# A change to a kernel

A Trainium2 kernel in raw Bass. Each change is traced through the code before it is run; then its result is given, and at the end why.

## The inputs

From the reference program:

~~~python
kernel_name = 'mk_vit_tower_postln_d4_tok_img768_r4_2fa9ba'
~~~

The reference program's inputs, by name, type and shape:

~~~text
x: float32 [64, 3, 96, 96]
L0_tok_W_proj: float32 [192, 768]
L0_tok_b_proj: float32 [192]
L0_attn_W_up: float32 [192, 576]
L0_attn_conv_w: float32 [288, 1, 4]
L0_attn_conv_b: float32 [288]
L0_attn_Wq: float32 [288, 288]
L0_attn_Wk: float32 [288, 288]
L0_attn_Wv: float32 [288, 288]
L0_attn_Wi: float32 [864, 8]
L0_attn_bi: float32 [8]
L0_attn_Wf: float32 [864, 8]
L0_attn_bf: float32 [8]
L0_attn_norm_w: float32 [288]
L0_attn_skip: float32 []
L0_attn_W_down: float32 [288, 192]
L0_ffn_w_in: float32 [1024, 192]
L0_ffn_g_in: float32 [192]
L0_ffn_w_out: float32 [192, 512]
L0_ffn_g_out: float32 [512]
L1_attn_w_qkv: float32 [576, 192]
L1_attn_b_qkv: float32 [576]
L1_attn_w_proj: float32 [192, 192]
L1_attn_b_proj: float32 [192]
L1_attn_projection: float32 [64, 16]
L1_ffn_ln1_g: float32 [192]
L1_ffn_ln1_b: float32 [192]
L1_ffn_qkv_w: float32 [192, 576]
L1_ffn_qkv_b: float32 [576]
L1_ffn_proj_w: float32 [192, 192]
L1_ffn_proj_b: float32 [192]
L1_ffn_ln2_g: float32 [192]
L1_ffn_ln2_b: float32 [192]
L1_ffn_gate_w: float32 [192, 8]
L1_ffn_w1: float32 [8, 192, 768]
L1_ffn_b1: float32 [8, 768]
L1_ffn_w2: float32 [8, 768, 192]
L1_ffn_b2: float32 [8, 192]
L2_attn_W_mem: float32 [192, 204]
L2_attn_conv_k: float32 [4, 1, 204]
L2_attn_W_q: float32 [192, 768]
L2_attn_theta_d_raw: float32 [1, 1, 12, 16, 4]
L2_attn_decay_slopes: float32 [12]
L2_attn_score_scale: float32 [12]
L2_attn_tanh_scale: float32 [12]
L2_attn_W_re: float32 [12, 16, 96]
L2_attn_W_im: float32 [12, 16, 96]
L2_attn_norm_scale: float32 [1, 1, 12, 16]
L2_attn_gate_W: float32 [192, 12]
L2_attn_gate_b: float32 [12]
L2_attn_skip_down_W: float32 [192, 48]
L2_attn_skip_up_W: float32 [48, 1152]
L2_attn_highway_scale: float32 [1, 1, 12, 1]
L2_attn_out_W: float32 [576, 192]
L2_ffn_gate_w: float32 [16, 192]
L2_ffn_shared_wg: float32 [2, 192, 768]
L2_ffn_shared_wu: float32 [2, 192, 768]
L2_ffn_shared_wd: float32 [2, 768, 192]
L2_ffn_wg: float32 [16, 192, 768]
L2_ffn_wu: float32 [16, 192, 768]
L2_ffn_wd: float32 [16, 768, 192]
L3_attn_w_in: float32 [576, 192]
L3_attn_w_out: float32 [192, 192]
L3_ffn_router_w: float32 [192, 8]
L3_ffn_wi: float32 [8, 192, 768]
L3_ffn_wo: float32 [8, 768, 192]
~~~

## The kernel

This version passes the check below. Parts that the changes do not touch are left out, as marked.

~~~python
from contextlib import ExitStack
import concourse.bass as bass
from concourse import mybir
F32 = mybir.dt.float32
BF16 = mybir.dt.bfloat16
ALU = mybir.AluOpType
ACT = mybir.ActivationFunctionType
AX = mybir.AxisListType.X
AXY = mybir.AxisListType.XY
D = 192
CH = 96
IMG = 36
# ... lines 13 to 15 left out
NP = NT // G
C = G * T
# ... lines 18 to 20 left out
BLOCK = 128
MAXB = 51
TOK = 64 * IMG
DEPTH = (TOK + BLOCK - 1) // BLOCK
WAY = 4
FF = 512
LAST = D + 2
# ... lines 28 to 37 left out
    def then(self, ins, sem=None):
# ... lines 39 to 52 left out
        self.psum, self.bank, self.cst = cst.get("psum"), 0, cst
        self.own, self.before = [], cst.get("semaphores", [])
# ... lines 55 to 177 left out
        ins = make(L.u)
# ... lines 179 to 217 left out
        py = S.ps([128, 4, 512])
# ... lines 219 to 251 left out
def clear_rows(sp, cst, half):
    shelves = cst["xs"].rearrange("(a p) n -> p a n", p=BLOCK)[:, half * 8 * DEPTH:(half + 1) * 8 * DEPTH + half]
    sp.dma_start(shelves, cst["zeros"][:].unsqueeze(1).broadcast_to([128, 8 * DEPTH + half, LAST])).then_inc(cst["clean"], 16)
def weights_mlstm(S, A):
    NH, DH, INNER, MC = 8, 36, 288, 3
# ... lines 257 to 298 left out
def stage_mlstm(nc, A, h, cst):
    NH, DH, INNER, MC = 8, 36, 288, 3
    QS = DH ** -0.5
    ident = cst["ident"]
    with Stage(nc, "ml", cst) as S:
# ... lines 304 to 307 left out
        wgx = S.sb("wgx", [128, 2, 128])
        wuv = S.sb("wuv", [128, 2, INNER])
        hT = S.sb("hT", [128, 2, 2, C])
# ... lines 311 to 313 left out
        xs = S.sb("xs", [128, MC, C])
# ... lines 315 to 331 left out
        bank = lambda b: S.psum[:, b, :]
        (s_w, s_fix, s_mean, s_wv, p_wuv, s_wuv, p_wg, c_wgm, p_wgx, s_gate, p_A, c_A, p_up, c_xm, c_z, c_conv, c_xs, c_sz, c_sk, g_y,
         p_v, c_v, g_f, g_e, g_l, g_line, g_i, g_m, g_t, g_r, p_q, c_q, p_k, c_k, p_t, c_thr, p_d, c_e, p_s, c_c,
         p_o, n_sum, c_sq, n_line, n_var, n_ln, n_root, c_hn, p_hn, y_line, c_y, p_y, c_add) = S.sems(
            *("w fix mean wv p_wuv wuv p_wg c_wgm p_wgx gate p_A c_A p_up c_xm c_z c_conv c_xs c_sz c_sk g_y "
              "p_v c_v g_f g_e g_l g_line g_i g_m g_t g_r p_q c_q p_k c_k p_t c_thr p_d c_e p_s c_c "
              "p_o n_sum c_sq n_line n_var n_ln n_root c_hn p_hn y_line c_y p_y c_add").split())
        def cols(u):
            return slice(u * T, u * T + T)
        def pair(b, n, rows=128):
            return bank(b)[0:rows, 0:n * C].rearrange("p (m n) -> p m n", n=C)
        def heads(b):
            return S.psum[0:T, b:b + G, 0:NH * 37].rearrange("p u (h n) -> p u h n", n=37)
        with nc.Block() as block:
            @block.sync
            def _(sp):
                S.arrived(sp, s_w)
                S.clear_before(sp)
                clear_rows(sp, cst, 0)
            @block.gpsimd
            def _(pool):
                def products(p):
                    pool.wait_ge(c_xs, MC * (p + 1))
                    pool.wait_ge(c_sz, p + 1)
                    if p >= 2:
                        pool.wait_ge(c_y, p - 1)
                    pool.tensor_tensor(scale[:, p % 2], sz[:], nw[:].unsqueeze(2).broadcast_to([128, MC, C]), ALU.mult)
                    pool.wait_ge(c_sk, p + 1)
                    pool.tensor_tensor(shift[:, p % 2], shift[:, p % 2], sz[:], ALU.mult).then_inc(g_y, 1)
                F = Chain(pool, s_fix)
                F.then(pool.memset(vs[:], 1.0))
                bits.constants(pool)
                for p in range(NP):
                    products(p)
                    if p in (5, 9):
                        rest.power(pool, p // 5 if p == 9 else 0)
                rest.power(pool, 2)
            @block.tensor
            def _(pe):
                def turn(p):
                    if p:
                        pe.wait_ge(c_v, p)
                    for k in range(2):
                        for u in range(G):
                            o = k * C + u * T
                            ins = pe.transpose(bank(0)[:, o:o + T], h[:, 2 * p + u, 64 * k:64 * k + 128], ident[0:T, 0:T])
                    ins.then_inc(p_A, 1)
                def up(p):
                    pe.wait_ge(c_A, p + 1)
                    if p:
                        pe.wait_ge(c_v, p)
                    def out(m):
                        b, half = ((0, 0), (0, 1), (1, 0), (2, 0), (4, 0), (4, 1))[m]
                        return bank(b)[:, half * C:half * C + C]
                    for m in range(2 * MC):
                        if p and m == 4:
                            pe.wait_ge(c_q, 2 * p - 1)
                            pe.wait_ge(g_i, p)
                        side = m in (2, 4, 5)
                        pe.matmul(out(m), wup[:, side, m * 128:(m + 1) * 128], hT[:, p % 2, side, :],
                                  start=m not in (1, 5), stop=False, skip_group_check=True)
                    for pair_of in ((0, 2), (1, 4), (3, 5)):
                        for side, m in enumerate(pair_of):
                            r = slice(64 - 64 * side, 128 - 64 * side)
                            ins = pe.matmul(out(m), wup[r, 1 - side, m * 128:(m + 1) * 128], hT[r, p % 2, 1 - side, :],
                                            start=False, stop=True, skip_group_check=True)
                            if m in (1, 2, 5):
                                ins.then_inc(p_up, 1)
                def values(p):
                    pe.wait_ge(c_xm, 2 * p + 2)
                    pe.wait_ge(c_z, 2 * p + 1)
                    for u in range(G):
                        if p:
                            pe.wait_ge(c_e, 4 * (p - 1) + u + 1)
                        pe.matmul(bank(u)[0:T, 0:INNER], hT[:, p % 2, u, cols(u)], wuv[:, u, :], start=True, stop=False)
                    for u in range(G):
                        r = slice(64 - 64 * u, 128 - 64 * u)
                        ins = pe.matmul(bank(u)[0:T, 0:INNER], hT[r, p % 2, 1 - u, cols(u)], wuv[r, 1 - u, :], start=False, stop=True)
                    ins.then_inc(p_v, 1)
                def project(p, w, b0, done, gate):
                    def out(m):
                        return bank(b0 + m // 2)[:, m % 2 * C:m % 2 * C + C]
# ... lines 414 to 430 stand in the diff
                    project(p, wq, 4, p_q, True)
                def keys(p):
                    if p:
                        pe.wait_ge(c_c, 4 * p)
                    project(p, wk, 6, p_k, False)
                def thresholds(p):
                    pe.wait_ge(g_t, p + 1)
                    for u in range(G):
                        ins = pe.transpose(bank(3)[0:T, u * NH:u * NH + NH], gf[:, 5, cols(u)], ident[0:NH, 0:NH])
                    ins.then_inc(p_t, 1)
                def scores(p):
                    pe.wait_ge(g_r, p + 1)
                    pe.wait_ge(g_m, 2 * p + 2)
                    pe.wait_ge(c_q, 2 * p + 2)
                    pe.wait_ge(c_k, 2 * p + 2)
                    pe.wait_ge(c_thr, p + 1)
                    if p:
                        pe.wait_ge(c_add, p)
                    if p == 4:
                        pe.wait_ge(bits.scaled, 1)
                    for u in range(G):
                        for a in range(2):
                            if p + 1 < NP:
                                pe.wait_ge(*((c_xm, 2 * p + 3 + a) if u == 0 else (c_z, 2 * p + 4)))
                            r = slice(64 * a, 64 * a + 64)
                            pe.matmul(bank(4 * u + a)[0:T, 0:4 * T], left[r, cols(u)], right[r, u].rearrange("p j n -> p (j n)"),
                                      start=True, stop=True).then_inc(p_d, 1)
                        if u == 0 and p + 1 < NP:
                            pe.wait_ge(c_z, 2 * p + 3)
                        for j in range(4):
                            for a in range(2):
                                r = slice(64 * a, 64 * a + 64)
                                ins = pe.matmul(bank(4 * u + 2 + a)[0:T, j * T:j * T + T], kT[r, j, cols(u)], qT[r, j, cols(u)],
# ... lines 464 to 469 stand in the diff
                            pe.wait_ge(c_c, 4 * p + 2 * u + a + 1)
                            if a == 0:
                                pe.wait_ge(c_c, 4 * p + 2)
                            for j in range(4):
# ... lines 474 to 480 stand in the diff
                        for m in range(MC):
                            at = (0, 128, INNER - 128)[m]
                            ins = pe.transpose(bank(2 + u)[:, m * T:m * T + T],
                                               hn[:, u].rearrange("p h n -> p (h n)")[:, at:at + 128], ident[0:T, 0:T])
                    ins.then_inc(p_hn, 1)
                def output(p):
                    pe.wait_ge(c_y, p + 1)
                    if p + 1 < NP:
                        pe.wait_ge(c_q, 2 * p + 4)
                    for u in range(G):
                        for k in range(MC):
                            r = slice(96 if k == MC - 1 else 0, 128)
                            ins = pe.matmul(bank(5)[0:T, u * D:u * D + D], y[r, k, cols(u)], wd[r, k, :], start=(k == 0), stop=(k == MC - 1))
                    ins.then_inc(p_y, 1)
                turn(0)
                pe.wait_ge(s_w, 1)
                up(0)
                for m in range(MC):
                    to = min((m + 1) * 128, INNER)
                    for k in range(8):
                        wT, w = (wqT, wgq) if k < 4 else (wkT, wgk)
                        pe.matmul(bank(3)[0:to - m * 128, m * 128:m * 128 + 128], wT[:, k % 4, m * 128:to], w[:, k % 4, :],
                                  start=(k == 0), stop=(k == 7))
                    for k in range(MC):
                        ins = pe.matmul(bank(5)[0:CH, m * 128:m * 128 + 128], wvT[:, k, m * CH:(m + 1) * CH], wgv[:, k, :],
                                        start=(k == 0), stop=(k == MC - 1))
                ins.then_inc(p_wg, 1)
                pe.wait_ge(s_wv, 1)
                for c in range(2):
                    for m in range(MC):
                        ins = pe.matmul(bank(6 + c)[:, 0:INNER], wupT[:, m, 64 * c:64 * c + 128], wv[:, m, :], start=(m == 0), stop=(m == MC - 1),
                                        skip_group_check=True)
                ins.then_inc(p_wuv, 1)
                pe.wait_ge(s_wuv, 1)
                values(0)
                pe.wait_ge(c_wgm, 1)
                for c in range(2):
                    for m in range(MC):
                        ins = pe.matmul(bank(6 + c)[:, INNER:INNER + 128], wupT[:, m, 64 * c:64 * c + 128], wgm[:, m, :],
                                        start=(m == 0), stop=(m == MC - 1))
# ... lines 521 to 526 stand in the diff
                up(1)
                for p in range(NP):
                    more = p + 1 < NP
                    scores(p)
                    if more:
                        values(p + 1)
# ... lines 533 to 541 stand in the diff
                    if p == 3:
                        pe.wait_ge(c_k, 2 * p + 4)
                        bits.totals(pe)
                    if more:
                        thresholds(p + 1)
                    if p + 2 < NP:
                        up(p + 2)
            @block.scalar
            def _(act):
                def turned(p):
                    act.wait_ge(p_A, p + 1)
                    act.copy(hT[:, p % 2], pair(0, 2)).then_inc(c_A, 1)
                def raised(p):
                    act.wait_ge(p_up, 3 * p + 2)
                    act.copy(xm[:, 0:2], pair(0, 2)).then_inc(c_xm, 1)
                    act.copy(xm[:, 2], bank(1)[:, 0:C]).then_inc(c_xm, 1)
                    act.wait_ge(p_up, 3 * p + 3)
                    act.copy(zr[:, 0], bank(2)[:, 0:C]).then_inc(c_z, 1)
                    act.copy(zr[:, 1:3], pair(4, 2)).then_inc(c_z, 1)
                def silu(p):
                    if p:
                        act.wait_ge(g_y, p)
                    for m in range(MC):
                        act.wait_ge(c_conv, MC * p + m + 1)
                        act.activation(xs[:, m], xc[:, m], ACT.Silu).then_inc(c_xs, 1)
                    act.wait_ge(c_z, 2 * p + 2)
                    act.activation(sz[:], zr[:], ACT.Silu).then_inc(c_sz, 1)
                    act.wait_ge(c_xs, MC * (p + 1))
                    if p >= 2:
                        act.wait_ge(c_y, p - 1)
                    act.activation(shift[:, p % 2], xs[:], ACT.Copy, scale=skip[:, 0:1]).then_inc(c_sk, 1)
                def decays(p):
                    for u in range(G):
                        for a in range(2):
                            i = 2 * u + a
                            act.wait_ge(p_d, 4 * p + i + 1)
                            if p:
                                act.wait_ge(c_c, 4 * (p - 1) + i + 1)
                            act.activation(dd[:, u, a], bank(4 * u + a)[0:T, 0:4 * T], ACT.Exp).then_inc(c_e, 1)
                def squares(p):
                    act.wait_ge(n_sum, p + 1)
                    act.activation(sq[:], heads(2)[:, :, :, 0:DH], ACT.Square).then_inc(c_sq, 1)
                def roots(p):
                    act.wait_ge(n_var, p + 1)
                    act.activation(sm[:, 4], sm[:, 3], ACT.Ln).then_inc(n_ln, 1)
                    act.wait_ge(n_ln, p + 1)
                    act.activation(sm[:, 4], sm[:, 4], ACT.Exp, scale=-0.5).then_inc(n_root, 1)
                def gates(p):
                    act.wait_ge(g_f, p + 1)
                    act.activation(gf[:, 1], gf[:, 1], ACT.Exp, scale=-1.0).then_inc(g_e, 1)
                    act.wait_ge(g_e, p + 1)
                    act.activation(gf[:, 1], gf[:, 1], ACT.Ln, bias=1.0).then_inc(g_l, 1)
                def queries(p):
                    act.wait_ge(g_i, p + 1)
                    for i in range(2):
                        act.wait_ge(p_q, 2 * p + i + 1)
                        act.copy(qT[:, 2 * i:2 * i + 2], pair(4 + i, 2, 128)).then_inc(c_q, 1)
                def thresholds(p):
                    act.wait_ge(p_t, p + 1)
                    if p:
                        act.wait_ge(n_var, p)
                    act.activation(thr[:].rearrange("p u h -> p (u h)"), bank(3)[0:T, 0:G * NH], ACT.Exp).then_inc(c_thr, 1)
                def spread_peaks(p):
                    act.wait_ge(g_m, 2 * p + 2)
                    for j in range(4):
                        ins = act.activation(right[:, :, j, :], gm[:].rearrange("p (u n) -> p u n", u=G), ACT.Identity, scale=pick[:, j:j + 1])
                    ins.then_inc(g_r, 1)
                turned(0)
                raised(0)
                silu(0)
                turned(1)
                act.preload_act_table_set(EXP_LN)
                gates(0)
                queries(0)
                spread_peaks(0)
                thresholds(0)
                raised(1)
                for p in range(NP):
                    more = p + 1 < NP
                    decays(p)
# ... lines 622 to 641 left out
            def _(dve):
# ... lines 643 to 659 left out
                def values(p):
                    dve.wait_ge(p_v, p + 1)
                    if p >= 2:
                        dve.wait_ge(p_o, p - 1)
# ... lines 664 to 686 left out
                def weigh(p):
                    for u in range(G):
                        dve.wait_ge(p_s, 2 * p + u + 1)
                        for a in range(2):
                            dve.wait_ge(c_e, 4 * p + 2 * u + a + 1)
                            dve.scalar_tensor_tensor(cc[:, u, a], bank(4 * u + 2 + a)[0:T, 0:4 * T], QS, dd[:, u, a],
                                                     ALU.mult, ALU.mult).then_inc(c_c, 1)
                def variances(p):
                    dve.wait_ge(p_o, p + 1)
# ... lines 696 to 755 left out
                dve.tensor_copy(wgx[:], S.psum[:, 6:8, INNER:INNER + 128]).then_inc(s_gate, 1)
# ... lines 757 to 807 left out
        self.bufs, self.bank, self.K = cst["ahead"]["bf"], S.psum[:, 7, :], None
# ... lines 809 to 871 left out
        bank = lambda b: S.psum[:, b, :]
# ... lines 873 to 1163 left out
    def __init__(self, S, h, groups, mv=None):
# ... lines 1165 to 1200 left out
def stage_performer(nc, A, h, cst):
    NH, DH, GR, M = 12, 16, 3, 64
    ident, same = cst["ident"], cst["same"]
    with Stage(nc, "pf", cst) as S:
        (wqk, wv, wo, proj) = cst["ahead"]["pf"]
        hT = S.sb("hT", [CH + 1, 2, 2, C])
# ... lines 1207 to 1216 left out
        bank = lambda b: S.psum[:, b, :]
        PO, BX, BY = 5, 6, 7
        (s_w, s_fix, s_half, p_A, c_A, p_q, c_q, p_k, c_k, p_v, c_v, p_fq, c_fq, p_fk, c_rl, c_fk, p_a, c_a,
         p_o, c_rd, c_o, p_y, c_y) = S.sems(
            *"w fix half p_A c_A p_q c_q p_k c_k p_v c_v p_fq c_fq p_fk c_rl c_fk p_a c_a p_o c_rd c_o p_y c_y".split())
        def cols(u):
            return slice(u * T, u * T + T)
        with nc.Block() as block:
# ... lines 1225 to 1231 left out
            def _(pool):
                F = Chain(pool, s_fix)
                F.then(pool.memset(hT[CH:CH + 1], 1.0))
# ... lines 1235 to 1240 left out
            def _(pe):
# ... lines 1242 to 1249 left out
                def project(p, b, m0):
                    for m in range(2):
                        for k in range(2):
                            n = CH + k
                            ins = pe.matmul(bank(b)[0:CH, m * C:m * C + C], wqk[0:n, k, (m0 + m) * CH:(m0 + m + 1) * CH],
                                            hT[0:n, p % 2, k, :], start=(k == 0), stop=(k == 1))
# ... lines 1256 to 1265 left out
                def values(p):
                    pe.wait_ge(c_q, p + 1)
                    for u in range(G):
                        for k in range(2):
                            n = CH + k
                            ins = pe.matmul(bank(BY)[0:T, u * D:u * D + D], hT[0:n, p % 2, k, cols(u)], wv[0:n, k, :],
                                            start=(k == 0), stop=(k == 1))
                    ins.then_inc(p_v, 1)
                def features(p, x, done):
                    for m in range(2):
                        for j in range(GR):
                            r = slice(32 * j, 32 * j + 32)
                            ins = pe.matmul(bank(j)[:, m * C:m * C + C], proj[r, :], x[r, m, :], start=(m == 0), stop=True,
                                            skip_group_check=True)
# ... lines 1280 to 1289 left out
                def products(t):
# ... lines 1291 to 1295 left out
                    for m in range(2):
                        for j in range(GR):
                            for e in range(2):
                                r = slice(64 * e, 64 * e + 64)
                                ins = pe.matmul(bank(2 * m + e)[0:T, j * T:j * T + T], fk[r, p % 2, j, m, cols(u)],
                                                fq[r, p % 2, j, m, cols(u)], start=(j == 0), stop=True, skip_group_check=True)
                        ins.then_inc(p_a, 1)
                def attend(t):
# ... lines 1304 to 1307 left out
                    for i in range(4):
                        pe.wait_ge(c_a, 4 * t + i + 1)
                        m, e = i // 2, i % 2
                        for total in range(2):
                            o = 2 * T * total + m * T
                            for j in range(GR):
                                w = half[:, e, :] if total else vz[:, p % 2, u, 3 * m + j, e, :]
                                ins = pe.matmul(bank(PO)[32 * j:32 * j + 32, o:o + T], w, aa[:, t % 2, i, j, :],
                                                start=(i == 0 and total == 0), stop=(e == 1), skip_group_check=True)
                    ins.then_inc(p_o, 1)
# ... lines 1318 to 1358 left out
            def _(act):
                def turned(p):
# ... lines 1361 to 1363 left out
                    act.copy(hT[0:CH, p % 2], bank(BX)[0:CH, 0:2 * C].rearrange("p (k n) -> p k n", k=2)).then_inc(c_A, 1)
# ... lines 1365 to 1374 left out
                def values(p):
                    act.wait_ge(p_v, p + 1)
                    if p >= 2:
                        act.wait_ge(p_o, 2 * (p - 1))
# ... lines 1379 to 1409 left out
            def _(dve):
# ... lines 1411 to 1417 left out
                def masked(t):
                    if t >= 2:
                        dve.wait_ge(p_o, t - 1)
# ... lines 1421 to 1424 left out
                def shares(t):
                    p, u = t // G, t % G
                    dve.wait_ge(p_o, t + 1)
# ... lines 1428 to 1473 left out
        ins = dve.bn_stats(self.st[:, t, :], self.src[:, t, :])
# ... lines 1475 to 1506 left out
def stage_attention(nc, A, h, cst):
    NH, DH, GR = 12, 16, 3
    ident, smask, side = cst["ident"], cst["smask"], cst["side"]
    with Stage(nc, "at", cst) as S:
# ... lines 1511 to 1513 left out
        hT = S.sb("hT", [CH + 1, 2, 2, C])
# ... lines 1515 to 1525 left out
        after = Rest(S, side, [(0, 8), (8, 16), (16, 20), (20, 22)], cst["mv"])
        bank = lambda b: S.psum[:, b, :]
        SC, TR, PO, BX, BY = (0, 1, 2), (3, 4), 5, 6, 7
        (s_w, s_fix, s_ready, s_line, s_var, s_root, s_r2, s_xn, p_A, c_A, p_q, c_q, p_k, c_k, p_v, c_v, p_s, c_mx, c_sub, c_e,
         p_t, c_t, p_o, c_rd, c_o, p_y, c_y) = S.sems(
            *"w fix ready line var root r2 xn p_A c_A p_q c_q p_k c_k p_v c_v p_s c_mx c_sub c_e p_t c_t p_o c_rd c_o p_y c_y".split())
        def cols(u):
            return slice(u * T, u * T + T)
        with nc.Block() as block:
# ... lines 1535 to 1539 left out
            def _(pool):
# ... lines 1541 to 1543 left out
                F.then(pool.memset(hT[CH:CH + 1], 1.0))
# ... lines 1545 to 1554 left out
            def _(pe):
# ... lines 1556 to 1566 left out
                def project(p, b, w, m, m0):
                    for k in range(2):
                        n = CH + k
                        ins = pe.matmul(bank(b)[0:CH, m * C:m * C + C], w[0:n, k, (m0 + m) * CH:(m0 + m + 1) * CH],
                                        hT[0:n, p % 2, k, :], start=(k == 0), stop=(k == 1))
# ... lines 1572 to 1585 left out
                def values(p):
                    pe.wait_ge(c_q, p + 1)
                    for u in range(G):
                        for k in range(2):
                            n = CH + k
                            ins = pe.matmul(bank(BY)[0:T, u * D:u * D + D], hT[0:n, p % 2, k, cols(u)], wv[0:n, k, :],
                                            start=(k == 0), stop=(k == 1))
                    ins.then_inc(p_v, 1)
                def scores(t):
# ... lines 1595 to 1597 left out
                    for j in range(GR):
                        if t:
                            pe.wait_ge(c_sub, GR * (t - 1) + j + 1)
                        pe.matmul(bank(SC[j])[0:T, 0:4 * T], identb[:], maskb[:], start=True, stop=False, skip_group_check=True)
                    for m in range(2):
                        for e in range(2):
                            for j in range(GR):
                                r = slice(32 * j, 32 * j + 32)
                                o = (2 * m + e) * T
                                ins = pe.matmul(bank(SC[j])[0:T, o:o + T], q[r, p % 2, m, cols(u)], kz[r, p % 2, m, e, cols(u)],
                                                start=False, stop=True, skip_group_check=True)
                    ins.then_inc(p_s, 1)
                def transposes(t, which):
                    pe.wait_ge(c_e, GR * t + GR)
# ... lines 1612 to 1617 left out
                def attend(t):
# ... lines 1619 to 1622 left out
                    for i in range(4):
                        pe.wait_ge(c_t, 4 * t + i + 1)
                        m, e = i // 2, i % 2
                        for total in range(2):
                            o = 2 * T * total + m * T
                            for j in range(GR):
                                w = half[:, e, :] if total else vz[:, p % 2, u, 3 * m + j, e, :]
                                ins = pe.matmul(bank(PO)[32 * j:32 * j + 32, o:o + T], w, pT[:, t % 2, i, j, :],
                                                start=(i == 0 and total == 0), stop=(e == 1), skip_group_check=True)
                    ins.then_inc(p_o, 1)
# ... lines 1633 to 1681 left out
            def _(act):
                def turned(p):
                    act.wait_ge(p_A, p + 1)
                    for k in range(2):
                        ins = act.activation(hT[0:CH, p % 2, k, :], bank(BX)[0:CH, k * C:k * C + C], ACT.Identity,
# ... lines 1687 to 1700 left out
                def turned_p(t, which):
                    for i in which:
                        act.wait_ge(p_t, 4 * t + i + 1)
                        if t >= 2:
                            act.wait_ge(p_o, t - 1)
                        act.copy(pT[:, t % 2, i], bank(TR[i % 2])[0:T, 0:GR * T].rearrange("p (j n) -> p j n", j=GR)).then_inc(c_t, 1)
                def exps(t):
                    for j in range(GR):
                        act.wait_ge(c_sub, GR * t + j + 1)
                        act.activation(pp[:, t % 2, j], pp[:, t % 2, j], ACT.Exp).then_inc(c_e, 1)
# ... lines 1711 to 1732 left out
            def _(dve):
# ... lines 1734 to 1750 left out
                def shares(t):
                    p, u = t // G, t % G
                    dve.wait_ge(p_o, t + 1)
# ... lines 1754 to 1816 left out
def send_rows(pool, cst, rows, TOP, tiles):
    for t in tiles:
        n = own(t)
        for c in range(TOP):
            at = bass.IndirectOffsetOnAxis(ap=cst["spots"][0:n, t, c:c + 1], axis=0)
            pool.indirect_dma_start(out=cst["xs"], out_offset=at, in_=rows[0:n, t, :], in_offset=None).then_inc(cst["sent"], 16)
# ... lines 1823 to 1851 left out
def make_route(kind):
# ... lines 1853 to 1856 left out
    def stage_route(nc, A, h, cst):
# ... lines 1858 to 1863 left out
        with Stage(nc, "rt_" + kind, cst) as S:
# ... lines 1865 to 1867 left out
            hT = S.sb("hT", [128, 2, 2, C])
# ... lines 1869 to 1873 left out
            both = S.sb("both", [T, NT, E]) if TOP == 2 else chose[:, :, 0]
# ... lines 1875 to 1885 left out
            (s_z, p_T, c_T, p_l, c_lo, c_m, p_m, c_slot, v, c_all, p_n, c_nb, p_e, c_d, c_e) = S.sems(
                *"z p_T c_T p_l c_lo c_m p_m c_slot v c_all p_n c_nb p_e c_d c_e".split())
            def turned(p):
                if kind == "swiglu":
                    return xT[:, :, p * C:(p + 1) * C]
                return hT[:, p % 2]
            with nc.Block() as block:
# ... lines 1893 to 1904 left out
                def _(pe):
# ... lines 1906 to 1915 left out
                    def logits(p):
# ... lines 1917 to 1921 left out
                        for u in range(G):
                            o, cols = (2 * p + u - groups[g][0]) * E, slice(u * T, (u + 1) * T)
# ... lines 1924 to 1952 left out
                def powers(act, g):
                    a, b = groups[g]
                    act.wait_ge(c_d, g + 1)
                    act.activation(lo[:, a:b, 0:E], lo[:, a:b, 0:E], ACT.Exp).then_inc(c_e, 1)
                @block.scalar
                def _(act):
# ... lines 1959 to 1973 left out
                    if gelu:
                        act.wait_ge(c_d, 1)
                        act.activation(sc[:, 1, :], sc[:, 0, :], ACT.Exp).then_inc(c_e, 1)
# ... lines 1977 to 1980 left out
                def _(dve):
# ... lines 1982 to 1986 left out
                    def sums(p):
                        at = slice(2 * p, 2 * p + 2)
# ... lines 1989 to 2012 left out
                    def place_rows(g):
                        a, b = groups[g]
                        n = b - a
                        if not gelu:
                            dve.wait_ge(c_e, g + 1)
# ... lines 2018 to 2050 left out
                    if gelu:
                        dve.wait_ge(c_e, 1)
# ... lines 2053 to 2124 left out
def make_blocks(kind):
# ... lines 2126 to 2137 left out
    def stage_blocks(nc, A, h, cst):
        ident, owner, place = cst["ident"], cst["owner"], cst["place"]
        shelves = cst["xs"].rearrange("(b p) n -> b p n", p=BLOCK)
# ... lines 2141 to 2144 left out
        with Stage(nc, "bl_" + kind, cst) as S:
# ... lines 2146 to 2171 left out
            s_all, s_w2, p_T, c_T, s_up, s_silu, s_hid, s_dn, c_y, c_line, c_var, g_root, c_z, c_to = S.sems(
# ... lines 2173 to 2179 left out
            with nc.Block() as block:
# ... lines 2181 to 2212 left out
                def _(pool):
# ... lines 2214 to 2217 left out
                    def scatter(n):
                        x, k = n % KY, n % KT
                        pool.wait_ge(c_z if last else c_y, n + 1)
# ... lines 2221 to 2237 left out
                def _(pe):
# ... lines 2239 to 2248 left out
                    def rise_wide(n):
# ... lines 2250 to 2252 left out
                        for j in range(HALF):
# ... lines 2254 to 2257 left out
                            for i, pair in enumerate(tiles_of_half(j)):
                                for side, (part, m) in enumerate(pair):
                                    o = part * HID + m * 128
                                    pe.matmul(up_tile(n, j, i, side), w[:, o:o + 128], xt[:, n % 2, side, :],
                                              start=(i == 0), stop=False, skip_group_check=True)
                    def rise_narrow(n):
                        w = w1[:, n % DEEP]
                        for j in range(HALF):
                            for i in range(3):
                                o = UP + (3 * j + i) * 128
                                for side in range(2):
                                    r = slice(64 - 64 * side, 128 - 64 * side)
                                    ins = pe.matmul(up_tile(n, j, i, side), w[r, o:o + 128], xt[r, n % 2, 1 - side, :],
                                                    start=False, stop=True, skip_group_check=True)
# ... lines 2272 to 2333 left out
                def _(dve):
# ... lines 2335 to 2390 left out
                    def level(n):
                        x = n % KEPT
                        dve.wait_ge(g_root, n + 1)
                        dve.tensor_scalar(y[:, x], y[:, x], mv[:, x, 0:1], rt[:, x:x + 1], ALU.subtract, ALU.mult).then_inc(c_z, 1)
# ... lines 2395 to 2428 left out
def stage_shared(nc, A, h, cst):
# ... lines 2430 to 2435 left out
    wg, iota, before, ones, upto, steps = [cst[k] for k in ("wgswiglu", "iota", "earlier", "ones", "upto", "steps")]
    with Stage(nc, "shared", cst) as S:
# ... lines 2438 to 2447 left out
        both = S.sb("both", [T, NT, E])
# ... lines 2449 to 2460 left out
        s_up, s_silu, s_hid, s_dn, s_acc, p_T, c_TA, c_TD, s_line, c_lo, c_m, c_slot, c_all, c_nb, c_d, c_e = S.sems(
            *"up silu hid dn acc p_T c_TA c_TD line c_lo c_m c_slot c_all c_nb c_d c_e".split())
# ... lines 2463 to 2470 left out
        with nc.Block() as block:
# ... lines 2472 to 2488 left out
            def _(pe):
# ... lines 2490 to 2497 left out
                def rise(n):
                    x, cols = n // NC, slice(n % NC * W, n % NC * W + W)
# ... lines 2500 to 2502 left out
                    for j in range(3):
                        if n:
                            pe.wait_ge(s_hid, (n - 1) * 3 + j + 1)
                        for i in range(2):
                            for part in range(2):
                                o = part * HID + (2 * j + i) * 128
                                pe.matmul(up[j][:, part * 2 + i, :], w[:, o:o + 128], xT[:, part, cols],
                                          start=(i == 0), stop=False, skip_group_check=True)
                    for j in range(3):
                        for i in range(2):
                            m = 2 * HID + (2 * j + i) * 128
                            for part in range(2):
                                r = slice(64 - 64 * part, 128 - 64 * part)
                                ins = pe.matmul(up[j][:, part * 2 + i, :], w[r, m:m + 128], xT[r, 1 - part, cols],
                                                start=False, stop=True, skip_group_check=True)
                        ins.then_inc(s_up, 1)
                def logits(p, n):
                    for u in range(G):
                        cols = slice(p * C + u * T, p * C + u * T + T)
                        for k in range(2):
                            pe.matmul(spare(n, 0, T, ASK + u * E, ASK + u * E + E), xT[:, k, cols], wg[:, k, :],
                                      start=(k == 0), stop=(k == 1), skip_group_check=True)
                def ranks(p, n):
                    pe.wait_ge(c_m, p + 1)
                    got = spare(n, 1, T, RANK, RANK + 2 * E)
                    pe.matmul(got, before[:], both[:, 2 * p:2 * p + 2], start=True, stop=False, skip_group_check=True)
                    pe.matmul(got, ones[:], base[:, 2 * p:2 * p + 2], start=False, stop=True, skip_group_check=True)
                def fall(n):
# ... lines 2531 to 2539 left out
                    if n == COUNT:
                        pe.wait_ge(c_all, 1)
                        pe.matmul(spare(n, 0, E, ASK, ASK + 1), base[:, NT, :], ones[:, 0:1], start=True, stop=True, skip_group_check=True)
                    if n == BASES:
                        pe.wait_ge(c_nb, 1)
                        pe.matmul(spare(n, 0, 128, ASK, ASK + 3 * E), nbT[:], upto[0:E, :, 0:E], start=True, stop=True, skip_group_check=True)
                    pe.wait_ge(s_hid, n * 3 + 3)
                    for u in range(G):
                        for k in range(KC):
                            ins = pe.matmul(dn[:, b, u, 0:D], hid[:, b, k, u * BLOCK:(u + 1) * BLOCK], w2[x][:, k, :],
                                            start=(k == 0), stop=(k == KC - 1), skip_group_check=True)
# ... lines 2551 to 2561 left out
            def _(act):
# ... lines 2563 to 2565 left out
                for n in range(N * NC):
# ... lines 2567 to 2571 left out
                    if n == GATES:
                        act.wait_ge(c_d, 1)
                        act.activation(lo[:], lo[:], ACT.Exp).then_inc(c_e, 1)
            @block.vector
            def _(dve):
# ... lines 2577 to 2639 left out
                def gates_found():
                    dve.wait_ge(c_e, 1)
# ... lines 2642 to 2675 left out
def weights_spectral(S, A):
# ... lines 2677 to 2698 left out
    gate = A["sp_wg"].rearrange("(k p) n -> p k n", p=CH)
    return bufs, [
        (wm[:], A["sp_wm"].rearrange("(k p) n -> p k n", p=CH)), (ck[:], bcast(A["sp_ck"], CH)), (ssc[:], bcast(A["sp_ss"], CH)),
        (wj[0:CH, 0, :, NM:ND], gate), (wj[CH:CH + 1, 0, 1, :], A["sp_gb"]),
# ... lines 2703 to 2709 left out
class SpectralWeights:
# ... lines 2711 to 2722 left out
    def step(self, dve, i):
# ... lines 2724 to 2769 left out
        elif i < self.STEPS:
            (r, g), v = ((64, 0), (0, 1))[(i - 11) // 2], (i - 11) % 2
            rows = slice(r, r + LAT)
# ... lines 2773 to 2775 left out
def stage_spectral(nc, A, h, cst):
# ... lines 2777 to 2781 left out
    with Stage(nc, "sp", cst) as S:
# ... lines 2783 to 2801 left out
        bank = lambda b: S.psum[:, b, :]
        banks = lambda b: S.psum[0:T, b:b + 2, 0:HF]
        (s_fix, p_A, c_A, g_s, p_z, c_z, z_line, c_th, c_lp, c_pw, c_tanh, p_x, c_x,
         p_q, c_q, g_phi, g_kw, v_kv, c_abs, c_sin, c_cos, v_cx, p_cs, c_mul, c_cs, g_add, f_line, v_ov, p_oT, c_oT,
         p_yg, c_sg, p_yv, c_yv, p_y, c_y) = S.sems(
            *("fix p_A c_A g_s p_z c_z z_line c_th c_lp c_pw c_tanh p_x c_x "
              "p_q c_q g_phi g_kw v_kv c_abs c_sin c_cos v_cx p_cs c_mul c_cs g_add f_line v_ov p_oT c_oT "
              "p_yg c_sg p_yv c_yv p_y c_y").split())
        def cols(u):
            return slice(u * T, u * T + T)
# ... lines 2812 to 2815 left out
        with nc.Block() as block:
# ... lines 2817 to 2880 left out
            def _(pe):
# ... lines 2882 to 2890 left out
                def keys(p):
# ... lines 2892 to 2894 left out
                    for u in range(G):
                        for s in range(4):
                            for k in range(2):
                                n = CH + 1 if (s, k) == (0, 1) else CH
                                w = NM if s else ND
                                ins = pe.matmul(bank(0)[0:T, u * ND:u * ND + w], hs[0:n, p % 2, s, k, cols(u)], wj[0:n, s, k, 0:w],
                                                start=(s == 0 and k == 0), stop=(s == 3 and k == 1), skip_group_check=True)
# ... lines 2902 to 2934 left out
                def turn_back(p):
                    pe.wait_ge(v_ov, p + 1)
                    pe.wait_ge(c_mul, 4 * p + 4)
                    if p + 1 < NP:
                        pe.wait_ge(c_z, p + 2)
                    for u in range(G):
                        for i in range(3):
                            ins = pe.transpose(bank((7, 0)[u])[:, i * T:i * T + T],
                                               ov[:, u, 4 * i:4 * i + 4].rearrange("p h r n -> p (h r n)"), ident[0:T, 0:T])
                    ins.then_inc(p_oT, 1)
# ... lines 2945 to 2974 left out
                for p in range(NP):
# ... lines 2976 to 2983 left out
                    turn_back(p)
# ... lines 2985 to 2992 left out
            def _(act):
# ... lines 2994 to 2998 left out
                def keys(p):
# ... lines 3000 to 3002 left out
                    act.copy(zs[:], bank(0)[0:T, 0:G * ND].rearrange("p (u n) -> p u n", u=G)).then_inc(c_z, 1)
# ... lines 3004 to 3078 left out
            def _(dve):
# ... lines 3080 to 3084 left out
                def keys(p):
                    dve.wait_ge(c_z, p + 1)
# ... lines 3087 to 3185 left out
def stage_quantised(nc, A, h, cst):
    NH, DH, GR, HT = 12, 16, 3, NT * T
    ident, side = cst["ident"], cst["side"]
    hT = cst["xT"][0:CH]
    with Stage(nc, "qa", cst) as S:
# ... lines 3191 to 3225 left out
        bank = lambda b: S.psum[:, b, :]
        (s_w, s_fix, s_line, s_max, p_mx, v_top, p_all, s_ready, s_tm, p_A, c_A, p_q, c_q, p_k, c_k, p_v, c_v, a_z, c_z, g_line, g_v, p_s, c_s,
         c_int, v_mx, g_sub, c_exp, v_sum, v_rp, p_vb, c_vb0, c_vb1, g_p0, g_p1, a_r, p_t, c_t0, c_t1, p_o, c_o, a_h, g_h,
         a_c, c_cT, p_y, c_y, a_y, v_y, g_r, s_st, a_root, a_n, a_q, c_b, p_T, v_h, v_nr) = S.sems(
            *("w fix line max p_mx v_top p_all ready tm p_A c_A p_q c_q p_k c_k p_v c_v a_z c_z g_line g_v p_s c_s "
              "c_int v_mx g_sub c_exp v_sum v_rp p_vb c_vb0 c_vb1 g_p0 g_p1 a_r p_t c_t0 c_t1 p_o c_o a_h g_h "
# ... lines 3232 to 3234 left out
        def pair(p):
            return slice(p * C, p * C + C)
# ... lines 3237 to 3248 left out
        with nc.Block() as block:
# ... lines 3250 to 3258 left out
            def _(pool):
# ... lines 3260 to 3276 left out
                for p in range(NP + 1):
# ... lines 3278 to 3280 left out
                    if p:
                        pool.wait_ge(a_h, p)
                        pool.tensor_scalar(hT[:, :, pair(p - 1)], hT[:, :, pair(p - 1)], ROUND, sc[0:CH, H_:H_ + 1], ALU.subtract,
                                           ALU.mult).then_inc(g_h, 1)
                pool.wait_ge(g_h, NP)
                for p in range(NP):
                    pool.wait_ge(v_y, p + 1)
                    pool.tensor_tensor(yf[:, :, pair(p)], yf[:, :, pair(p)], hT[:, :, pair(p)], ALU.add).then_inc(g_r, 1)
# ... lines 3289 to 3295 left out
            def _(pe):
# ... lines 3297 to 3305 left out
                def project(p, first, m0, made, freed):
                    if p >= 2:
                        pe.wait_ge(freed, p - 1)
                    for m in range(2):
                        for c in range(2):
                            o = (m0 + m) * CH
                            ins = pe.matmul(bank(first + p % 2)[0:CH, m * C:m * C + C], wi[:, c, o:o + CH], hT[:, c, pair(p)],
                                            start=(c == 0), stop=(c == 1))
                    ins.then_inc(made, 1)
                def values(p):
                    if p >= 2:
                        pe.wait_ge(c_v, p - 1)
                    for u in range(G):
                        o = p * C + u * T
                        for c in range(2):
                            ins = pe.matmul(bank(6 + p % 2)[0:T, u * D:u * D + D], hT[:, c, o:o + T], wi[:, c, 2 * D:3 * D],
                                            start=(c == 0), stop=(c == 1))
                    ins.then_inc(p_v, 1)
                def scores(t):
                    p, u, b = t // G, t % G, GR * (t % 2)
                    pe.wait_ge(c_z, 3 * p + 3)
                    if t >= 2:
                        pe.wait_ge(c_s, t - 1)
                    for m in range(2):
                        for i in range(3):
                            for j in range(GR):
                                r = slice(32 * j, 32 * j + 32)
                                o = u * T + i * IMG
                                ins = pe.matmul(bank(b + j)[0:T, 2 * m * IMG:2 * (m + 1) * IMG], q3[r, p % 2, m, u, i * T:(i + 1) * T],
                                                kz[r, p % 2, m, :, o:o + IMG], start=(i == 0), stop=(i == 2), skip_group_check=True)
# ... lines 3336 to 3358 left out
                def attend(t):
# ... lines 3360 to 3370 left out
                    ins.then_inc(p_o, 1)
# ... lines 3372 to 3380 left out
                def turn_back(p):
                    pe.wait_ge(a_q, p + 1)
                    if p >= 2:
                        pe.wait_ge(c_b, p - 1)
                    for u in range(G):
                        for m in range(2):
                            o = p * C + u * T
                            ins = pe.transpose(bank(4 + p % 2)[0:T, u * D + m * CH:u * D + (m + 1) * CH], yf[:, m, o:o + T],
                                               ident[0:CH, 0:CH])
                    ins.then_inc(p_T, 1)
# ... lines 3391 to 3430 left out
                for p in range(NP):
                    turn_back(p)
            @block.scalar
            def _(act):
                def turned(p):
                    act.wait_ge(p_A, p + 1)
                    act.copy(hT[:, :, pair(p)], per_m(bank(p % 2)[0:CH, 0:2 * C])).then_inc(c_A, 1)
# ... lines 3438 to 3462 left out
                def lifted(p):
# ... lines 3464 to 3466 left out
                    scaled(hT[:, :, pair(p)], H_, a_h)
                def turned_p(p):
                    t = G * p + 1
                    act.wait_ge(p_t, t + 1)
                    if p >= 2:
                        act.wait_ge(p_o, t - 3)
                    act.activation(pT[:, t % 4].rearrange("p i n -> p (i n)"), bank(t % 4)[0:T, 0:4 * T], ACT.Identity,
                                   bias=rnd[0:T, 1:2]).then_inc(c_t[1], 1)
                def attended(p):
                    act.wait_ge(p_o, G * p + 2)
# ... lines 3477 to 3548 left out
            def _(dve):
# ... lines 3550 to 3576 left out
                def whole(p):
# ... lines 3578 to 3581 left out
                    dve.tensor_scalar(own, q[:, :, pair(p)].rearrange("p m (a n) -> p m a n", n=IMG), ROUND, None,
                                      ALU.subtract).then_inc(c_z, 1)
                    for e in range(2):
                        dve.tensor_scalar(kz[:, p % 2, :, e, :], k[:, :, pair(p)], ROUND, kmask[:, e:e + 1], ALU.subtract,
                                          ALU.mult).then_inc(c_z, 1)
# ... lines 3587 to 3600 left out
                def turned_p(p):
                    t = G * p
                    dve.wait_ge(p_t, t + 1)
                    if p >= 2:
                        dve.wait_ge(p_o, t - 3)
# ... lines 3606 to 3781 left out
def tower(nc, A, out, h_in=None):
    cst = {}
    with Stage(nc, "tower", cst) as S:
# ... lines 3785 to 3790 left out
        cst["psum"] = S.ctx.enter_context(nc.psum_tensor("psum", [128, 8, 512], F32))
        cst["wide"] = S.sb("side", [128, NT, D])
        cst["side"] = cst["wide"][0:T]
        cst["xs"] = nc.dram_tensor("rows_in", ((16 * DEPTH + 1) * BLOCK, LAST), F32, kind="Internal").ap()
        cst["both"] = nc.dram_tensor("rows_shared", (TOK, D), F32, kind="Internal").ap()
# ... lines 3796 to 3842 left out
def layout(I):
# ... lines 3844 to 3921 left out
    def packed(*parts):
# ... lines 3923 to 3930 left out
        tail = np.concatenate([s[:, r].reshape(len(s), 64, -1) for s, r in zip(sides[::-1], (slice(0, 64), slice(128, 192)))], 1)
# ... lines 3932 to 3958 left out
    for k in range(12):
        g, e = k // 2, k % 2
        top, low = (0, 64) if g % 2 == 0 else (64, 0)
        for v in range(2):
            c, s = slice(64 * e, 64 * e + 48), slice(48 * v, 48 * v + 48)
# ... lines 3964 to 4002 left out
~~~

## The check

Each version is built for the chip and then run in the instruction-level simulator with its race detector on. The run must end, and the outputs must be finite and agree with the reference within bounds. A version can fail by a data race, a semaphore race, a deadlock, NaN or inf, wrong values, a read of memory that it has not written, or a refusal by the build. The simulator fills memory that was never written with NaN and refuses most reads of bytes that still belong to an earlier tile. The race detector takes semaphore waits and drains, with what follows from them, as order. Queue order serves between TensorE's matmuls and transposes, except in the row-tile case below; on another engine it does not order a compute instruction's write after an earlier compute instruction's read, whatever the distance. It also counts as data races, when nothing orders them, two engines on one PSUM bank and 32-partition quadrant, reads included; two matmuls from different row tiles of one tiling mode into one bank and quadrant; and two Pool instructions in which different Q7 cores both read or both write the same 16 partitions, the cores being counted from each operand's start partition. A wait on an engine's compute instruction covers its earlier compute instructions. Most reads of SBUF or PSUM bytes last written under another tensor's name are refused, padding included.

## Change 1, to the kernel above

~~~diff
--- before.py
+++ after.py
@@ -414,17 +414,18 @@
                     for m in range(4):
                         for k in range(2):
                             pe.wait_ge(c_xs, MC * p + k + 1)
-                            pe.matmul(out(m), w[:, k, m * 128:(m + 1) * 128], xs[:, k, :], start=(m % 2 == 0 and k == 0), stop=False,
-                                      skip_group_check=True)
-                        if gate and m == 0:
-                            pe.matmul(out(0), wgx[:, 0, :], hT[:, p % 2, 0, :], start=False, stop=False, skip_group_check=True)
-                            pe.matmul(out(0), wgx[64:128, 1, :], hT[64:128, p % 2, 1, :], start=False, stop=False, skip_group_check=True)
+                            pe.matmul(out(m), w[:, k, m * 128:(m + 1) * 128], xs[:, k, :],
+                                      start=(m % 2 == 0 and k == 0 and not (gate and m == 0)), stop=False, skip_group_check=True)
                     pe.wait_ge(c_xs, MC * (p + 1))
                     for m in (0, 2, 1, 3):
                         r = slice(32 * (m // 2), 32 * (m // 2) + 32)
                         ins = pe.matmul(out(m), w[r, 2, m * 128:(m + 1) * 128], xs[r, 2, :], start=False, stop=True, skip_group_check=True)
                         if m % 2:
                             ins.then_inc(done, 1)
+                def gates_of_input(p, k):
+                    pe.wait_ge(*((c_e, 4 * p) if p else (c_z, 2)))
+                    r = slice(64 * k, 128)
+                    pe.matmul(bank(4)[:, 0:C], wgx[r, k, :], hT[r, p % 2, k, :], start=(k == 0), stop=False, skip_group_check=True)
                 def queries(p):
                     if p:
                         pe.wait_ge(c_e, 4 * p)
@@ -464,6 +465,7 @@
                                                 start=(j == 0), stop=True, skip_group_check=True)
                         ins.then_inc(p_s, 1)
                 def attend(p):
+                    more = p + 1 < NP
                     pe.wait_ge(c_v, p + 1)
                     for u in range(G):
                         for a in range(2):
@@ -474,7 +476,10 @@
                                 hd = 2 * j + a
                                 ins = pe.matmul(bank(2 + u)[0:T, hd * 37:hd * 37 + 37], cc[:, u, a, j * T:j * T + T], vs[:, p % 2, u, hd, :],
                                                 start=(a == 0 and j == 0), stop=True, skip_group_check=True)
-                    ins.then_inc(p_o, 1)
+                            if (u, a) == (1, 1):
+                                ins.then_inc(p_o, 1)
+                            if more and u == 0:
+                                gates_of_input(p + 1, a)
                 def turn_back(p):
                     pe.wait_ge(c_hn, p + 1)
                     for u in range(G):
@@ -521,6 +526,8 @@
                 ins.then_inc(p_wgx, 1)
                 turn(1)
                 pe.wait_ge(s_gate, 1)
+                gates_of_input(0, 0)
+                gates_of_input(0, 1)
                 queries(0)
                 keys(0)
                 thresholds(0)
@@ -533,9 +540,9 @@
                     attend(p)
                     if more:
                         queries(p + 1)
-                    turn_back(p)
                     if p + 2 < NP:
                         turn(p + 2)
+                    turn_back(p)
                     if more:
                         keys(p + 1)
                     output(p)
~~~

### Trace

1. The diff, hunk by hunk.
   - `project`: the two `wgx` matmuls leave the m == 0 group. `start` becomes `m % 2 == 0 and k == 0 and not (gate and m == 0)`. Bank 4.
   - New `gates_of_input(p, k)`: waits c_e or c_z, then writes `bank(4)[:, 0:C]` from `wgx` and `hT[r, p % 2, k]`, with start on k == 0.
   - `attend`: adds `more`.
   - `attend`: p_o is attached inside the loop at (1, 1), and `gates_of_input(p + 1, a)` follows the u == 0 groups.
   - Prologue: both gate calls for pair 0 are issued before `queries(0)`.
   - Loop: `turn(p + 2)` moves ahead of `turn_back(p)`. It touches bank 0, p_A and c_v.

2. Accumulation in bank 4. The k = 0 gate matmul has `start=True`, all 128 partitions and columns 0:C. By the Trainium skill's PSUM page this clears the written bits of the whole 2 KiB bank on all four quadrants, then overwrites. The k = 1 matmul has `start=False` on the same columns, so it adds. In `project`, m = 0 now has start false for both k and adds. m = 1 goes to columns C:2C of bank 4, whose bits are clear; its k = 0 overwrites and its k = 1 adds. m = 2 still starts bank 5. `keys` calls with gate False, so m = 0 starts bank 6 as before. The sum has the same terms in another order.

3. Could another matmul write bank 4 between the gate pair and `queries`? For pair p + 1 the PE queue holds attend(p): u = 0, a = 0; gate 0; u = 0, a = 1; gate 1; then the u = 1 groups; then `queries(p + 1)`. The attend matmuls go to `bank(2 + u)`, which is 2 or 3, so a start there clears other banks. In the prologue the gates sit directly before `queries(0)`. Nothing intervenes.

4. Bank 4 before the gate write. Its users are `up` (m = 4, 5), `scores` u = 1, a = 0, and `project`. For p = 0, c_z ≥ 2 is reached only after `act.copy(zr[:, 1:3], pair(4, 2))` of `raised(0)`, the read of up(0)'s output. For pair p + 1 the wait is c_e ≥ 4p + 4.
   - p = 0: c_e ≥ 4, so all four Exp reads of decays(0) are over, including index 2 on bank 4.
   - p = 5: c_e ≥ 24, which is decays(5) complete.
   - The last pair has `more` false, so no gate is issued.

   The read by `raised(p + 1)` is behind the c_z ≥ 2p + 4 wait in scores, u = 1. Reads of the former query contents are behind c_q ≥ 2p + 2 in scores, and ACT `queries` itself waits g_i first. No reader of bank 4 remains.

5. Row tiles. Gate k = 1 uses rows 64:128. The scores matmul into bank 4 uses `left[0:64]`, a different 64-row tile, so queue order alone would not serve. The chain p_d, Exp, c_e and the PE wait orders the two. `up` m = 4, 5 narrow matmuls use rows 0:64; the earlier ones are ordered by c_z. The following ones in up(p + 2) come after c_q ≥ 2p + 3, whose ACT copy follows the finished query group. The k = 0 gate has 128 rows and the later tails have 32 rows, so neither shares the 64-row mode. This suspicion closes on semaphores.

6. Operands. `wgx` is [128, 2, 128]; `wgx[64:128, 1, :]` and `hT[64:128, ...]` are the slices the removed lines used, and k = 0 takes all rows. `wgx` is written by the DVE copy with s_gate, and `pe.wait_ge(s_gate, 1)` stands before gate 0. `hT[:, (p + 1) % 2]` is written by `turned(p + 1)`, and up(p + 1), issued earlier on PE, waited c_A ≥ p + 2. The next overwrite, by turned(p + 3), needs p_A from turn(p + 3), an iteration later. Both operands were written and are stable.

7. Can the c_e wait inside attend hang? c_e = 4p + 4 needs p_d 4p + 4, issued in scores(p), and c_c of the previous pair for buffer reuse. The printed `decays` waits name nothing that attend(p) produces. ACT reaches decays(p) first in its loop body. The same c_e wait stood in `queries(p + 1)` after attend, so it only comes earlier.

8. The p_o increment. At (1, 1), `ins` is the last j = 3 matmul of attend; the gate calls happen only for u == 0 and have their own instruction, so `ins` is not replaced. One increment per pair, 1 to NP, as before.

9. Moved `turn(p + 2)`: its wait is c_v ≥ p + 2. It writes bank 0, whose contents are values(p + 1), read by DVE before that count. `turn_back` writes banks 2 and 3, so the swap brings no shared bank. The ACT copy then writes `hT[:, p % 2]`; its readers up(p), values(p) and the gates of p lie earlier on PE, before p_A. In the first trip, turn(2) writes after c_v ≥ 2, and hT slot 0 was last read by pair 0's gates, in the prologue.

10. Could c_v ≥ p + 2 now need turn_back(p)? DVE `values(p + 1)` waits p_v ≥ p + 2, issued after scores(p), and p_o ≥ p at most, from attend(p − 1). Neither needs turn_back(p). A hang would need DVE to place values(p + 1) behind work that waits on p_hn of pair p. The DVE loop order is in left-out lines. No printed wait forms a cycle.

11. Does anything rely on p_A to prove turn_back(p) over? The reuse of hn for pair p + 1 follows p_o of p + 1, which PE issues after turn_back(p), so the printed chain still covers it. Bank 2 and 3 reuse by PE stays in queue order after turn_back. `turn` reads h tiles 2p + 4 and 2p + 5, which output(p) does not concern.

12. Weighing. The riskiest new access is gate k = 1 from row tile 64 into bank 4 after scores from row tile 0; `pe.wait_ge(*((c_e, 4 * p) if p else (c_z, 2)))` closes it. The start flag is carried over correctly to the gate matmul. The only open point is the unseen DVE order behind c_v, where nothing printed shows a cycle. The forecast is that the version passes.

Verdict before the run: it passes the check (chance of passing: 86 in 100).

### Result

The version passed the check. It also gave the right result on a Trainium2 chip.

## Why change 1 passed

A near version failed with a data race:

~~~text
PsumBankConflict: PSUM bank conflict (core 0): PE WRITE(psum) and the earlier Activation READ(psum) both use PSUM bank 4, partitions 0-31, and nothing orders them: the earlier instruction is Activation instruction #5 and engine PE is only synchronized with Activation instructions through #4.
Prior Instruction I-2132 : ACT TensorCopy out=[dt.float32@ml_zr_set+216:[[648, 128], [1, 432]]] in=[dt.float32@psum_set+2048:[[4096, 128], [1, 432]]]  update:S[ml_c_z]++1
[cut]
~~~

From that version to this one:

~~~diff
--- before.py
+++ after.py
@@ -424,6 +424,5 @@
                             ins.then_inc(done, 1)
                 def gates_of_input(p, k):
-                    if p:
-                        pe.wait_ge(c_e, 4 * p)
+                    pe.wait_ge(*((c_e, 4 * p) if p else (c_z, 2)))
                     r = slice(64 * k, 128)
                     pe.matmul(bank(4)[:, 0:C], wgx[r, k, :], hT[r, p % 2, k, :], start=(k == 0), stop=False, skip_group_check=True)
~~~

The easiest place to break was the first use of bank 4. `raised(0)` ends with `act.copy(zr[:, 1:3], pair(4, 2)).then_inc(c_z, 1)`, which reads that bank, and the prologue's `gates_of_input(0, 0)` overwrites it.

Before the change the gate matmuls stood in `project`, behind `pe.wait_ge(c_xs, MC * p + k + 1)`. The Silu that raises `c_xs` follows `raised(0)` on ACT, and a wait on an engine's compute instruction covers its earlier compute instructions. Issuing the gates earlier lost that cover.

The near version waited only under `if p:`. Its message names the pair: PE's write, and ACT's read of bank 4, 432 columns into `ml_zr_set+216`, raising `ml_c_z`. PE was synchronized only through ACT instruction #4. That is the copy to `zr[:, 0]`, covered by `values(0)`, which waits `pe.wait_ge(c_z, 2 * p + 1)`, that is, 1. Instruction #5 raises `c_z` to 2, exactly what `(c_z, 2)` now waits for.

For later pairs, `(c_e, 4 * p)` covers the Exp reads of the previous scores in bank 4.

The rule is that two engines on one PSUM bank and quadrant need an order. The message applies it, and the Trainium skill's PSUM page states it for the hardware.

The trace in hindsight. The forecast was right. Step 4 decided it: for pair 0, `c_z` ≥ 2 is reached only after the copy from `pair(4, 2)`, the very read named in the near version's message. Step 10 left the DVE loop order open, since those lines are left out; the passing run and the right result on the chip settle that the moved `turn` does not hang. Step 11's claim about reuse of `hn` also leaned on unprinted DVE lines.

To carry over. When a matmul that starts a PSUM bank is issued ahead of waits it used to sit behind, check, in the first trip too, which of those waits covered another engine's last read of that bank, and match the semaphore count to that read rather than to the one before it.
